# Query normalisation folded into the softmax exponent, and the inverse square root batched per sequence and moved to GpSimd, in the local-attention projection

A Trainium2 kernel in Tile, reviewed for correctness before it was run.

## The reference

~~~python
import numpy as np
import jax
import jax.numpy as jnp
def _softmax(x, axis=-1):
    return jax.nn.softmax(x, axis=axis)
def _gelu(x):
    return jax.nn.gelu(x, approximate=True)
def _silu(x):
    return jax.nn.silu(x)
def _sigmoid(x):
    return jax.nn.sigmoid(x)
def _layernorm(x, axis=-1, eps=1e-05):
    m = jnp.mean(x, axis=axis, keepdims=True)
    v = jnp.var(x, axis=axis, keepdims=True)
    return (x - m) / jnp.sqrt(v + eps)
def _scatter_add(tgt, idx, src, axis=0):
    return tgt.at[idx].add(src)
def _segment_sum(src, seg, n):
    return jax.ops.segment_sum(src, seg, n)
kernel_name = 'mk_flamingo_gated_d1_seqx_r8_77eb4d'
def setup_inputs(seed: int=0):
    np.random.seed(seed)
    _w = jnp.asarray
    def _rec_inputs():
        import jax
        import jax.numpy as jnp
        _rk = jax.random.key(seed)
        x = 7.22e-05 + 1 * jax.random.normal(jax.random.fold_in(_rk, 1), (8, 256, 128), jnp.float32)
        _lenS = 256 - jax.random.randint(jax.random.fold_in(_rk, 7), (8,), 0, max(1, 256 // 4) + 1, jnp.int32)
        _lenS2 = 256 - jax.random.randint(jax.random.fold_in(_rk, 8), (8,), 0, max(1, 256 // 4) + 1, jnp.int32)
        _ctx_1024P = jax.random.normal(jax.random.fold_in(_rk, 11), (8, 16, 128), jnp.float32)
        _ctx_1024c = jax.random.dirichlet(jax.random.fold_in(_rk, 511), 0.3 * jnp.ones((16,), jnp.float32), (8, 256))
        _ctx_1024t = jnp.einsum('bsk,bkd->bsd', _ctx_1024c, _ctx_1024P)
        _ctx_1024t = _ctx_1024t * jax.lax.rsqrt(jnp.mean(jnp.square(_ctx_1024t)) + 1e-12) * 0.953939
        ctx_1024 = 4.13588e-05 + 0.999923 * (_ctx_1024t + 0.3 * jax.random.normal(jax.random.fold_in(_rk, 611), (8, 256, 128), jnp.float32))
        _g = jax.random.normal(jax.random.fold_in(_rk, 9001), (2, 1), jnp.float32)
        _g = jnp.sign(_g) * jnp.maximum(jnp.abs(_g), 1.0) + (_g == 0) * 1.0
        g_xattn = _g[0]
        g_ffn = _g[1]
        return (x, ctx_1024, g_xattn, g_ffn)
    x, ctx_1024, g_xattn, g_ffn = _rec_inputs()
    def _L0_xattn_setup():
        import jax, jax.numpy as jnp
        import numpy as np
        H = 16
        D_MODEL = 128
        D_K = D_MODEL // H
        def _split_heads(x, B, T):
            return x.reshape(B, T, H, D_K).transpose(0, 2, 1, 3)
        key = jax.random.key(seed)
        ks = jax.random.split(key, 11)
        B, T = (4, 256)
        s = 1.0 / np.sqrt(D_MODEL)
        inp = {'query': jax.random.normal(ks[0], (B, T, D_MODEL), jnp.float32), 'key': jax.random.normal(ks[1], (B, T, D_MODEL), jnp.float32), 'value': jax.random.normal(ks[2], (B, T, D_MODEL), jnp.float32), 'Wq': jax.random.normal(ks[3], (D_MODEL, D_MODEL), jnp.float32) * s, 'bq': jnp.zeros((D_MODEL,), jnp.float32), 'Wk': jax.random.normal(ks[4], (D_MODEL, D_MODEL), jnp.float32) * s, 'bk': jnp.zeros((D_MODEL,), jnp.float32), 'Wv': jax.random.normal(ks[5], (D_MODEL, D_MODEL), jnp.float32) * s, 'bv': jnp.zeros((D_MODEL,), jnp.float32), 'Wo': jax.random.normal(ks[6], (D_MODEL, D_MODEL), jnp.float32) * s, 'bo': jnp.zeros((D_MODEL,), jnp.float32)}
        return inp
    _L0_xattn_all = _L0_xattn_setup()
    _L0_xattn_in = {k: v for k, v in _L0_xattn_all.items() if k in ('Wq', 'bq', 'Wk', 'bk', 'Wv', 'bv', 'Wo', 'bo')}
    del _L0_xattn_all
    def _L0_ffn_setup():
        import jax, jax.numpy as jnp
        import numpy as np
        DIM = 128
        DEPTH = 6
        HEADS = 16
        DIM_HEAD = 64
        WINDOW = 32
        INNER = HEADS * DIM_HEAD
        DIM_INNER = int(DIM * 4 * 2 / 3)
        QK_SCALE = 8.0
        def shift_tokens(t):
            a, s = jnp.split(t, 2, -1)
            s = jnp.pad(s, ((0, 0), (1, 0), (0, 0)))[:, :-1]
            return jnp.concatenate([a, s], -1)
        def l2norm(t):
            return t / jnp.maximum(jnp.linalg.norm(t, axis=-1, keepdims=True), 1e-12)
        def rotate_half(x):
            x1, x2 = jnp.split(x, 2, -1)
            return jnp.concatenate([-x2, x1], -1)
        def rotary_tables(n):
            half = jnp.arange(0, DIM_HEAD, 2, dtype=jnp.float32)
            inv_freq = 1.0 / 10000.0 ** (half / DIM_HEAD)
            t = jnp.arange(n, dtype=jnp.float32)
            freqs = t[:, None] * inv_freq[None, :]
            freqs = jnp.concatenate([freqs, freqs], -1)
            base_scale = (half + 0.4 * DIM_HEAD) / (1.4 * DIM_HEAD)
            power = (t - n // 2) / (WINDOW // 2)
            scale = base_scale[None, :] ** power[:, None]
            scale = jnp.concatenate([scale, scale], -1)
            return (freqs, scale)
        def local_attention(q, k, v):
            b, h, n, d = q.shape
            w = WINDOW
            nw = n // w
            bq = q.reshape(b, h, nw, w, d)
            bk = k.reshape(b, h, nw, w, d)
            bv = v.reshape(b, h, nw, w, d)
            def look(t):
                p = jnp.pad(t, ((0, 0), (0, 0), (1, 0), (0, 0), (0, 0)))
                return jnp.concatenate([p[:, :, :nw], p[:, :, 1:]], axis=3)
            bk2, bv2 = (look(bk), look(bv))
            seq = jnp.arange(n).reshape(nw, w)
            seq_p = jnp.pad(seq, ((1, 0), (0, 0)), constant_values=-1)
            jt = jnp.concatenate([seq_p[:nw], seq_p[1:]], axis=1)
            it = seq[:, :, None]
            jb = jt[:, None, :]
            mask = (it < jb) | (it > jb + w) | (jb == -1)
            sim = jnp.einsum('bhwie,bhwje->bhwij', bq, bk2) * QK_SCALE
            sim = jnp.where(mask, -jnp.finfo(sim.dtype).max, sim)
            attn = jax.nn.softmax(sim, -1)
            out = jnp.einsum('bhwij,bhwje->bhwie', attn, bv2)
            return out.reshape(b, h, n, d)
        def attn_layer(x, Wqkv, qs, ksc, Wo):
            b, n, _ = x.shape
            qkv = x @ Wqkv
            q, k, v = jnp.split(qkv, 3, -1)
            sh = lambda t: t.reshape(b, n, HEADS, DIM_HEAD).transpose(0, 2, 1, 3)
            q, k, v = (sh(q), sh(k), sh(v))
            q = l2norm(q) * qs
            k = l2norm(k) * ksc
            freqs, scale = rotary_tables(n)
            cos, sin = (jnp.cos(freqs), jnp.sin(freqs))
            q = q * cos * scale + rotate_half(q) * sin * scale
            inv = 1.0 / scale
            k = k * cos * inv + rotate_half(k) * sin * inv
            out = local_attention(q, k, v)
            out = out.transpose(0, 2, 1, 3).reshape(b, n, INNER)
            return out @ Wo
        def ffn_layer(x, g, bln, W1, b1, W2, b2):
            mu = x.mean(-1, keepdims=True)
            var = ((x - mu) ** 2).mean(-1, keepdims=True)
            xn = (x - mu) / jnp.sqrt(var + 1e-05) * g + bln
            hg = xn @ W1 + b1
            a, gate = jnp.split(hg, 2, -1)
            return a * jax.nn.gelu(gate, approximate=False) @ W2 + b2
        key = jax.random.key(seed)
        ks = jax.random.split(key, 8)
        B, N = (2, 256)
        init = lambda k, shape: jax.random.normal(k, shape, jnp.float32) * 0.02
        return {'x': jax.random.normal(ks[0], (B, N, DIM), jnp.float32), 'Wqkv': init(ks[1], (DEPTH, DIM, 3 * INNER)), 'q_scale': jnp.ones((DEPTH, DIM_HEAD), jnp.float32), 'k_scale': jnp.ones((DEPTH, DIM_HEAD), jnp.float32), 'Wo': init(ks[2], (DEPTH, INNER, DIM)), 'ln_g': jnp.ones((DEPTH, DIM), jnp.float32), 'ln_b': jnp.zeros((DEPTH, DIM), jnp.float32), 'W1': init(ks[3], (DEPTH, DIM, 2 * DIM_INNER)), 'b1': jnp.zeros((DEPTH, 2 * DIM_INNER), jnp.float32), 'W2': init(ks[4], (DEPTH, DIM_INNER, DIM)), 'b2': jnp.zeros((DEPTH, DIM), jnp.float32)}
    _L0_ffn_all = _L0_ffn_setup()
    _L0_ffn_in = {k: v for k, v in _L0_ffn_all.items() if k in ('Wqkv', 'q_scale', 'k_scale', 'Wo', 'ln_g', 'ln_b', 'W1', 'b1', 'W2', 'b2')}
    del _L0_ffn_all
    return {'x': x, 'ctx_1024': ctx_1024, 'g_xattn': g_xattn, 'g_ffn': g_ffn, 'L0_xattn_Wq': _L0_xattn_in['Wq'], 'L0_xattn_bq': _L0_xattn_in['bq'], 'L0_xattn_Wk': _L0_xattn_in['Wk'], 'L0_xattn_bk': _L0_xattn_in['bk'], 'L0_xattn_Wv': _L0_xattn_in['Wv'], 'L0_xattn_bv': _L0_xattn_in['bv'], 'L0_xattn_Wo': _L0_xattn_in['Wo'], 'L0_xattn_bo': _L0_xattn_in['bo'], 'L0_ffn_Wqkv': _L0_ffn_in['Wqkv'], 'L0_ffn_q_scale': _L0_ffn_in['q_scale'], 'L0_ffn_k_scale': _L0_ffn_in['k_scale'], 'L0_ffn_Wo': _L0_ffn_in['Wo'], 'L0_ffn_ln_g': _L0_ffn_in['ln_g'], 'L0_ffn_ln_b': _L0_ffn_in['ln_b'], 'L0_ffn_W1': _L0_ffn_in['W1'], 'L0_ffn_b1': _L0_ffn_in['b1'], 'L0_ffn_W2': _L0_ffn_in['W2'], 'L0_ffn_b2': _L0_ffn_in['b2']}
def reference(x, ctx_1024, g_xattn, g_ffn, L0_xattn_Wq, L0_xattn_bq, L0_xattn_Wk, L0_xattn_bk, L0_xattn_Wv, L0_xattn_bv, L0_xattn_Wo, L0_xattn_bo, L0_ffn_Wqkv, L0_ffn_q_scale, L0_ffn_k_scale, L0_ffn_Wo, L0_ffn_ln_g, L0_ffn_ln_b, L0_ffn_W1, L0_ffn_b1, L0_ffn_W2, L0_ffn_b2):
    import jax
    import jax.numpy as jnp
    def _L0_xattn_ref(query, key, value, Wq, bq, Wk, bk, Wv, bv, Wo, bo):
        import jax, jax.numpy as jnp
        import numpy as np
        H = 16
        D_MODEL = 128
        D_K = D_MODEL // H
        def _split_heads(x, B, T):
            return x.reshape(B, T, H, D_K).transpose(0, 2, 1, 3)
        B, T, _ = query.shape
        q = _split_heads(query @ Wq.T + bq, B, T)
        k = _split_heads(key @ Wk.T + bk, B, key.shape[1])
        v = _split_heads(value @ Wv.T + bv, B, value.shape[1])
        scores = jnp.einsum('bhqd,bhkd->bhqk', q, k) / jnp.sqrt(jnp.float32(D_K)).astype(q.dtype)
        weights = jax.nn.softmax(scores, axis=-1)
        x = jnp.einsum('bhqk,bhkd->bhqd', weights, v)
        x = x.transpose(0, 2, 1, 3).reshape(B, T, H * D_K)
        return x @ Wo.T + bo
    def _L0_ffn_ref(x, Wqkv, q_scale, k_scale, Wo, ln_g, ln_b, W1, b1, W2, b2):
        import jax, jax.numpy as jnp
        import numpy as np
        DIM = 128
        DEPTH = 6
        HEADS = 16
        DIM_HEAD = 64
        WINDOW = 32
        INNER = HEADS * DIM_HEAD
        DIM_INNER = int(DIM * 4 * 2 / 3)
        QK_SCALE = 8.0
        def shift_tokens(t):
            a, s = jnp.split(t, 2, -1)
            s = jnp.pad(s, ((0, 0), (1, 0), (0, 0)))[:, :-1]
            return jnp.concatenate([a, s], -1)
        def l2norm(t):
            return t / jnp.maximum(jnp.linalg.norm(t, axis=-1, keepdims=True), 1e-12)
        def rotate_half(x):
            x1, x2 = jnp.split(x, 2, -1)
            return jnp.concatenate([-x2, x1], -1)
        def rotary_tables(n):
            half = jnp.arange(0, DIM_HEAD, 2, dtype=jnp.float32)
            inv_freq = 1.0 / 10000.0 ** (half / DIM_HEAD)
            t = jnp.arange(n, dtype=jnp.float32)
            freqs = t[:, None] * inv_freq[None, :]
            freqs = jnp.concatenate([freqs, freqs], -1)
            base_scale = (half + 0.4 * DIM_HEAD) / (1.4 * DIM_HEAD)
            power = (t - n // 2) / (WINDOW // 2)
            scale = base_scale[None, :] ** power[:, None]
            scale = jnp.concatenate([scale, scale], -1)
            return (freqs, scale)
        def local_attention(q, k, v):
            b, h, n, d = q.shape
            w = WINDOW
            nw = n // w
            bq = q.reshape(b, h, nw, w, d)
            bk = k.reshape(b, h, nw, w, d)
            bv = v.reshape(b, h, nw, w, d)
            def look(t):
                p = jnp.pad(t, ((0, 0), (0, 0), (1, 0), (0, 0), (0, 0)))
                return jnp.concatenate([p[:, :, :nw], p[:, :, 1:]], axis=3)
            bk2, bv2 = (look(bk), look(bv))
            seq = jnp.arange(n).reshape(nw, w)
            seq_p = jnp.pad(seq, ((1, 0), (0, 0)), constant_values=-1)
            jt = jnp.concatenate([seq_p[:nw], seq_p[1:]], axis=1)
            it = seq[:, :, None]
            jb = jt[:, None, :]
            mask = (it < jb) | (it > jb + w) | (jb == -1)
            sim = jnp.einsum('bhwie,bhwje->bhwij', bq, bk2) * QK_SCALE
            sim = jnp.where(mask, -jnp.finfo(sim.dtype).max, sim)
            attn = jax.nn.softmax(sim, -1)
            out = jnp.einsum('bhwij,bhwje->bhwie', attn, bv2)
            return out.reshape(b, h, n, d)
        def attn_layer(x, Wqkv, qs, ksc, Wo):
            b, n, _ = x.shape
            qkv = x @ Wqkv
            q, k, v = jnp.split(qkv, 3, -1)
            sh = lambda t: t.reshape(b, n, HEADS, DIM_HEAD).transpose(0, 2, 1, 3)
            q, k, v = (sh(q), sh(k), sh(v))
            q = l2norm(q) * qs
            k = l2norm(k) * ksc
            freqs, scale = rotary_tables(n)
            cos, sin = (jnp.cos(freqs), jnp.sin(freqs))
            q = q * cos * scale + rotate_half(q) * sin * scale
            inv = 1.0 / scale
            k = k * cos * inv + rotate_half(k) * sin * inv
            out = local_attention(q, k, v)
            out = out.transpose(0, 2, 1, 3).reshape(b, n, INNER)
            return out @ Wo
        def ffn_layer(x, g, bln, W1, b1, W2, b2):
            mu = x.mean(-1, keepdims=True)
            var = ((x - mu) ** 2).mean(-1, keepdims=True)
            xn = (x - mu) / jnp.sqrt(var + 1e-05) * g + bln
            hg = xn @ W1 + b1
            a, gate = jnp.split(hg, 2, -1)
            return a * jax.nn.gelu(gate, approximate=False) @ W2 + b2
        for i in range(DEPTH):
            x = attn_layer(shift_tokens(x), Wqkv[i], q_scale[i], k_scale[i], Wo[i]) + x
            x = ffn_layer(shift_tokens(x), ln_g[i], ln_b[i], W1[i], b1[i], W2[i], b2[i]) + x
        return x
    x = x + jnp.tanh(g_xattn[0]) * _L0_xattn_ref(_layernorm(x, axis=-1), ctx_1024, ctx_1024, L0_xattn_Wq, L0_xattn_bq, L0_xattn_Wk, L0_xattn_bk, L0_xattn_Wv, L0_xattn_bv, L0_xattn_Wo, L0_xattn_bo)
    x = x + jnp.tanh(g_ffn[0]) * _L0_ffn_ref(_layernorm(x, axis=-1), L0_ffn_Wqkv, L0_ffn_q_scale, L0_ffn_k_scale, L0_ffn_Wo, L0_ffn_ln_g, L0_ffn_ln_b, L0_ffn_W1, L0_ffn_b1, L0_ffn_W2, L0_ffn_b2)
    return x
_drawn_inputs = setup_inputs
def setup_inputs(seed=0):
    import zlib
    import numpy as np
    out = dict(_drawn_inputs(seed))
    spreads = {'L0_xattn_bq': (0.0, 0.449),
     'L0_xattn_bk': (0.0, 0.8),
     'L0_xattn_bv': (0.0, 0.1),
     'L0_xattn_bo': (0.0, 0.1),
     'L0_ffn_q_scale': (1.0, 0.2),
     'L0_ffn_k_scale': (1.0, 0.2),
     'L0_ffn_ln_g': (1.0, 0.6),
     'L0_ffn_ln_b': (0.0, 0.745),
     'L0_ffn_b1': (0.0, 0.1),
     'L0_ffn_b2': (0.0, 0.1)}
    factors = {}
    for name, (base, spread) in spreads.items():
        noise = np.random.default_rng([zlib.crc32(name.encode()), seed]).standard_normal(out[name].shape)
        drawn = base * np.exp(spread * noise) if base else spread * noise
        out[name] = jnp.asarray(drawn.astype(out[name].dtype))
    for name, factor in factors.items():
        out[name] = (out[name] * factor).astype(out[name].dtype)
    return out
~~~

## The kernel before

This version passed the check below.

~~~python
from contextlib import ExitStack
import numpy as np
import concourse.bass as bass
import concourse.tile as tile
from concourse import mybir
from concourse.masks import make_identity
from concourse._compat import with_exitstack
F32 = mybir.dt.float32
BF16 = mybir.dt.bfloat16
I32 = mybir.dt.int32
AF = mybir.ActivationFunctionType
ALU = mybir.AluOpType
AX = mybir.AxisListType
PSUM = bass.MemoryType.PSUM
P = 128
B, T, D = 8, 256, 128
NT = T // P
XH, XD = 16, 8
DEPTH, HEADS, DH, WIN = 6, 16, 64, 32
INNER = HEADS * DH
NPAIR = HEADS // 2
FF = int(D * 4 * 2 / 3)
FCH = [(0, 128), (128, 128), (256, FF - 256)]
EPS = 1e-5
MASKED = -1e30
@with_exitstack
def tile_gated_block(ctx: ExitStack, tc: tile.TileContext, a: dict, out: bass.AP):
    nc = tc.nc
    const = ctx.enter_context(tc.tile_pool(name="const", bufs=1))
    state = ctx.enter_context(tc.tile_pool(name="state", bufs=1))
    wpool = ctx.enter_context(tc.tile_pool(name="weights", bufs=2))
    small = ctx.enter_context(tc.tile_pool(name="small", bufs=4))
    ident = const.tile([P, P], F32, name="ident")
    make_identity(nc, ident)
    ident_b = const.tile([P, P], BF16, name="ident_b")
    nc.vector.tensor_copy(ident_b, ident)
    half_neg = const.tile([P, 4], F32, name="half_neg")
    nc.gpsimd.memset(half_neg, -0.5)
    gate = {}
    for n in ("g_xattn", "g_ffn"):
        raw = const.tile([P, 1], F32, name=f"raw_{n}")
        nc.gpsimd.dma_start(raw, a[n].partition_broadcast(P))
        gate[n] = const.tile([P, 1], F32, name=f"tanh_{n}")
        nc.scalar.activation(gate[n], raw, AF.Tanh)
    def load_const(name, shape, src, dtype=F32):
        t = const.tile(shape, dtype, name=name)
        nc.gpsimd.dma_start(t, src)
        return t
    rope = {
        n: load_const(n, [P, NT, DH], a[n].rearrange("(t p) d -> p t d", p=P))
        for n in ("c_cos_q", "c_sin_q", "c_cos_k", "c_sin_k")
    }
    mask = load_const("mask", [P, WIN + P], a["c_mask"], BF16)
    mask_own = const.tile([P, 4, P], BF16, name="mask_own")
    mask_ext = const.tile([P, 3, WIN + P], BF16, name="mask_ext")
    for i in range(4):
        nc.vector.tensor_copy(mask_own[:, i, :], mask[:, WIN:])
    for i in range(3):
        nc.vector.tensor_copy(mask_ext[:, i, :], mask)
    qk_scale = {
        n: load_const(n, [P, DEPTH, DH], a[f"L0_ffn_{n}"].partition_broadcast(P))
        for n in ("q_scale", "k_scale")
    }
    with nc.allow_non_contiguous_dma(reason="small vectors onto partitions"):
        ln_g = load_const("ln_g", [P, DEPTH], a["L0_ffn_ln_g"].rearrange("l p -> p l"))
        ln_b = load_const("ln_b", [P, DEPTH], a["L0_ffn_ln_b"].rearrange("l p -> p l"))
        b2 = load_const("b2", [P, DEPTH], a["L0_ffn_b2"].rearrange("l p -> p l"))
        b1 = const.tile([P, 2, 3, DEPTH], F32, name="b1")
        for s in range(2):
            for c, (o, n) in enumerate(FCH):
                nc.gpsimd.dma_start(
                    b1[:n, s, c, :],
                    a["L0_ffn_b1"][:, s * FF + o : s * FF + o + n].rearrange("l p -> p l"),
                )
    x1 = [state.tile([P, NT, D], F32, name=f"x1_{b}") for b in range(B)]
    st = [state.tile([P, T + 1], F32, name=f"st_{b}") for b in range(B)]
    for b in range(B):
        nc.gpsimd.memset(st[b][64:, 0:1], 0.0)
    def inverse_sqrt(x, least):
        x = x.rearrange("p i h -> p (i h)")
        y = small.tile([P, 2 * HEADS], F32, tag="rn", name="rn")
        t = small.tile([P, 2 * HEADS], F32, tag="rn_t", name="rn_t")
        nc.vector.tensor_scalar(x, x, least, None, ALU.max)
        yi = y.bitcast(I32)
        nc.vector.tensor_scalar(yi, x.bitcast(I32), 1, None, ALU.logical_shift_right)
        nc.vector.tensor_scalar(yi, yi, -1.0, float(0x5F3759DF), ALU.mult, ALU.add)
        for _ in range(3):
            nc.vector.tensor_tensor(t, x, y, ALU.mult)
            nc.vector.scalar_tensor_tensor(t, t, -0.5, y, ALU.mult, ALU.mult)
            nc.vector.scalar_tensor_tensor(y, t, 1.5, y, ALU.add, ALU.mult)
        return y.rearrange("p (i h) -> p i h", i=2)
    def layer_norm(dst, srcs, tag):
        n = len(srcs)
        mv = small.tile([P, n, 2], F32, tag=f"mv{tag}", name="mv")
        for i, s in enumerate(srcs):
            stats = small.tile([P, 6], F32, tag="stats", name="stats")
            nc.vector.bn_stats(stats, s)
            nc.vector.bn_aggr(mv[:, i, :], stats)
        rstd = small.tile([P, n], F32, tag=f"rstd{tag}", name="rstd")
        nc.vector.tensor_scalar(rstd, mv[:, :, 1], EPS, None, ALU.add)
        nc.gpsimd.tensor_tensor(rstd, rstd, half_neg[:, :n], ALU.pow)
        for i, s in enumerate(srcs):
            nc.vector.tensor_scalar(
                dst[:, i, :], s, mv[:, i, 0:1], rstd[:, i : i + 1], ALU.subtract, ALU.mult
            )
    def load_layer(l):
        w = {}
        w["qkv"] = wpool.tile([P, 3 * INNER], F32, tag="qkv", name="w_qkv")
        for i in range(3):
            nc.sync.dma_start(
                w["qkv"][:, i * INNER : (i + 1) * INNER],
                a["L0_ffn_Wqkv"][l][:, i * INNER : (i + 1) * INNER],
            )
        w["o"] = wpool.tile([P, NPAIR, D], F32, tag="o", name="w_o")
        nc.sync.dma_start(w["o"], a["L0_ffn_Wo"][l].rearrange("(c p) d -> p c d", p=P))
        w["1"] = wpool.tile([P, 2 * FF], F32, tag="w1", name="w_1")
        nc.sync.dma_start(w["1"], a["L0_ffn_W1"][l])
        w["2"] = wpool.tile([P, 3, D], F32, tag="w2", name="w_2")
        for c, (o, n) in enumerate(FCH):
            nc.sync.dma_start(w["2"][:n, c, :], a["L0_ffn_W2"][l][o : o + n, :])
        for s in ("q", "k"):
            sc = qk_scale[f"{s}_scale"][:, l : l + 1, :]
            for n in ("cos", "sin"):
                w[n + s] = wpool.tile([P, NT, DH], F32, tag=n + s, name=n + s)
            nc.gpsimd.tensor_tensor(
                w["cos" + s], rope[f"c_cos_{s}"], sc.to_broadcast([P, NT, DH]), ALU.mult
            )
            for lo, hi in ((0, 32), (32, 0)):
                nc.gpsimd.tensor_tensor(
                    w["sin" + s][:, :, lo : lo + 32],
                    rope[f"c_sin_{s}"][:, :, lo : lo + 32],
                    sc[:, :, hi : hi + 32].to_broadcast([P, NT, 32]),
                    ALU.mult,
                )
        return w
    with ExitStack() as c1:
        xc = c1.enter_context(tc.tile_pool(name="x_const", bufs=1))
        io = c1.enter_context(tc.tile_pool(name="x_io", bufs=2))
        wk = c1.enter_context(tc.tile_pool(name="x_work", bufs=2))
        pp = c1.enter_context(tc.tile_pool(name="x_probs", bufs=4))
        ps_s = c1.enter_context(tc.tile_pool(name="x_ps_s", bufs=3, space=PSUM))
        ps_t = c1.enter_context(tc.tile_pool(name="x_ps_t", bufs=2, space=PSUM))
        ps_o = c1.enter_context(tc.tile_pool(name="x_ps_o", bufs=1, space=PSUM))
        ps_m = c1.enter_context(tc.tile_pool(name="x_ps_m", bufs=2, space=PSUM))
        w_nat = {}
        for n in ("Wq", "Wk", "Wv", "Wo"):
            w_nat[n] = xc.tile([P, D], F32, name=f"nat_{n}")
            nc.sync.dma_start(w_nat[n], a[f"L0_xattn_{n}"])
        bias_pad = {}
        for n in ("bq", "bk"):
            bias_pad[n] = xc.tile([P, 4], F32, name=f"pad_{n}")
            nc.vector.memset(bias_pad[n], 0.0)
            src = a[f"L0_xattn_{n}"].rearrange("(g j i) -> j i g", j=4, i=XD)
            for j in range(4):
                nc.gpsimd.dma_start(bias_pad[n][32 * j : 32 * j + XD, :], src[j])
        bias_row = {}
        for n in ("bv", "bo"):
            bias_row[n] = xc.tile([P, D], F32, name=f"row_{n}")
            nc.gpsimd.dma_start(bias_row[n], a[f"L0_xattn_{n}"].partition_broadcast(P))
        w_t = {}
        for n in ("Wq", "Wk", "Wv", "Wo"):
            pt = ps_m.tile([P, D], F32, tag="m", name="pw")
            nc.tensor.transpose(pt, w_nat[n], ident)
            if n in ("Wq", "Wk"):
                w_t[n] = xc.tile([P, 4, 4, 32], F32, name=f"t_{n}")
                nc.vector.memset(w_t[n], 0.0)
                nc.vector.tensor_copy(
                    w_t[n][:, :, :, 0:XD], pt.rearrange("p (g j i) -> p g j i", g=4, j=4)
                )
            else:
                w_t[n] = xc.tile([P, D], F32, name=f"t_{n}")
                nc.vector.tensor_copy(w_t[n], pt)
        for b in range(B):
            xin = io.tile([P, NT, D], F32, tag="xin", name="xin")
            cin = io.tile([P, NT, D], F32, tag="cin", name="cin")
            nc.sync.dma_start(xin, a["x"][b].rearrange("(t p) d -> p t d", p=P))
            nc.sync.dma_start(cin, a["ctx_1024"][b].rearrange("(t p) d -> p t d", p=P))
            if b == 0:
                w = load_layer(0)
            y = wk.tile([P, NT, D], F32, tag="y", name="y")
            layer_norm(y, [xin[:, t, :] for t in range(NT)], "x")
            act_t = {}
            for n, src in (("y", y), ("c", cin)):
                pt = ps_m.tile([P, T], F32, tag="m", name="pt")
                for t in range(NT):
                    nc.tensor.transpose(pt[:, t * P : (t + 1) * P], src[:, t, :], ident)
                act_t[n] = wk.tile([P, T], F32, tag=f"{n}T", name=f"{n}T")
                nc.scalar.copy(act_t[n], pt)
            qT = wk.tile([P, 4, T], F32, tag="qT", name="qT")
            kT = wk.tile([P, 4, T], F32, tag="kT", name="kT")
            for g2 in range(2):
                for dst, wn, src, bias in (
                    (qT, "Wq", "y", "bq"),
                    (kT, "Wk", "c", "bk"),
                ):
                    pm = ps_m.tile([P, 2, T], F32, tag="m", name="pm")
                    for i in range(2):
                        g = 2 * g2 + i
                        nc.tensor.matmul(
                            pm[:, i, :],
                            w_t[wn][:, g].rearrange("p j i -> p (j i)"),
                            act_t[src],
                            start=True,
                            stop=True,
                        )
                    for i in range(2):
                        g = 2 * g2 + i
                        if dst is qT:
                            nc.vector.tensor_scalar(
                                qT[:, g, :], pm[:, i, :], bias_pad[bias][:, g : g + 1],
                                XD ** -0.5, ALU.add, ALU.mult,
                            )
                        else:
                            nc.vector.tensor_scalar(
                                kT[:, g, :], pm[:, i, :], bias_pad[bias][:, g : g + 1],
                                None, ALU.add,
                            )
            v = wk.tile([P, NT, D], F32, tag="v", name="v")
            pm = ps_m.tile([P, NT, D], F32, tag="m", name="pv")
            for t in range(NT):
                nc.tensor.matmul(
                    pm[:, t, :], act_t["c"][:, t * P : (t + 1) * P], w_t["Wv"],
                    start=True, stop=True,
                )
            nc.vector.tensor_tensor(
                v, pm, bias_row["bv"].unsqueeze(1).to_broadcast([P, NT, D]), ALU.add
            )
            y2 = wk.tile([P, NT, D], F32, tag="y2", name="y2")
            for t in range(NT):
                nmax = small.tile([P, 4, 4], F32, tag="x_nmax", name="nmax")
                sums = small.tile([P, 4, 4], F32, tag="x_sums", name="sums")
                po = ps_o.tile([P, XH, XD], F32, tag="o", name="po")
                def scores(g0, j):
                    pss = ps_s.tile([P, 2, T], F32, tag="s", name="pss")
                    for i in range(2):
                        nc.tensor.matmul(
                            pss[:, i, :],
                            qT[32 * j : 32 * j + XD, g0 + i, t * P : (t + 1) * P],
                            kT[32 * j : 32 * j + XD, g0 + i, :],
                            start=True,
                            stop=True,
                        )
                    nc.vector.tensor_reduce(
                        nmax[:, g0 : g0 + 2, j], pss, AX.X, ALU.max, negate=True
                    )
                    pr = pp.tile([P, 2, T], F32, tag="pr", name="pr")
                    for i in range(2):
                        nc.scalar.activation(
                            pr[:, i, :], pss[:, i, :], AF.Exp,
                            bias=nmax[:, g0 + i, j : j + 1],
                            accum_out=sums[:, g0 + i, j : j + 1],
                        )
                    return pr
                def values(g0, j, pr, on_act):
                    ptr = ps_t.tile([P, 2, NT, P], F32, tag="t", name="ptr")
                    for i in range(2):
                        for kt in range(NT):
                            nc.tensor.transpose(
                                ptr[:, i, kt, :], pr[:, i, kt * P : (kt + 1) * P], ident
                            )
                    prT = pp.tile([P, 2, NT, P], F32, tag="prT", name="prT")
                    if on_act:
                        nc.scalar.copy(prT, ptr)
                    else:
                        nc.vector.tensor_copy(prT, ptr)
                    for i in range(2):
                        h = 4 * (g0 + i) + j
                        for kt in range(NT):
                            nc.tensor.matmul(
                                po[:, h, :], prT[:, i, kt, :],
                                v[:, kt, h * XD : (h + 1) * XD],
                                start=(kt == 0), stop=(kt == NT - 1),
                            )
                order = [(g0, j) for g0 in (0, 2) for j in range(4)]
                pend = []
                for n, (g0, j) in enumerate(order):
                    pend.append((g0, j, scores(g0, j), n % 4 == 0))
                    if len(pend) > 2:
                        values(*pend.pop(0))
                for p in pend:
                    values(*p)
                rs = small.tile([P, XH], F32, tag="x_rs", name="rs")
                nc.vector.reciprocal(rs, sums.rearrange("p g j -> p (g j)"))
                o = wk.tile([P, XH, XD], F32, tag="o", name="o")
                nc.vector.tensor_tensor(
                    o, po, rs.unsqueeze(2).to_broadcast([P, XH, XD]), ALU.mult
                )
                pt = ps_m.tile([P, P], F32, tag="m", name="pot")
                nc.tensor.transpose(pt, o.rearrange("p h d -> p (h d)"), ident)
                oT = wk.tile([P, P], F32, tag="oT", name="oT")
                nc.scalar.copy(oT, pt)
                pm = ps_m.tile([P, D], F32, tag="m", name="pout")
                nc.tensor.matmul(pm, oT, w_t["Wo"], start=True, stop=True)
                att = wk.tile([P, D], F32, tag="att", name="att")
                nc.vector.tensor_tensor(att, pm, bias_row["bo"], ALU.add)
                nc.vector.scalar_tensor_tensor(
                    x1[b][:, t, :], att, gate["g_xattn"], xin[:, t, :], ALU.mult, ALU.add
                )
            layer_norm(y2, [x1[b][:, t, :] for t in range(NT)], "x")
            pt = ps_m.tile([P, T], F32, tag="m", name="pst")
            for t in range(NT):
                nc.tensor.transpose(pt[:, t * P : (t + 1) * P], y2[:, t, :], ident)
            nc.vector.tensor_copy(st[b][0:64, 0:T], pt[0:64, :])
            nc.vector.tensor_copy(st[b][64:128, 1 : T + 1], pt[64:128, :])
    wk = ctx.enter_context(tc.tile_pool(name="work", bufs=2))
    tmp = ctx.enter_context(tc.tile_pool(name="tmp", bufs=2))
    pp = ctx.enter_context(tc.tile_pool(name="probs", bufs=3))
    ps_p = ctx.enter_context(tc.tile_pool(name="ps_p", bufs=2, space=PSUM))
    ps_s = ctx.enter_context(tc.tile_pool(name="ps_s", bufs=2, space=PSUM))
    ps_m = ctx.enter_context(tc.tile_pool(name="ps_m", bufs=2, space=PSUM))
    prT0 = state.tile([P, HEADS, P + WIN], F32, name="prT0")
    prT1 = state.tile([P, HEADS, P], F32, name="prT1")
    nc.gpsimd.memset(prT0[: P - WIN, :, P:], 0.0)
    def add_to_stream(b, pm, bias=None):
        for lo, c in ((0, 0), (64, 1)):
            s = st[b][lo : lo + 64, c : c + T]
            if bias is None:
                nc.vector.tensor_tensor(s, pm[lo : lo + 64, :], s, ALU.add)
            else:
                nc.vector.scalar_tensor_tensor(
                    s, pm[lo : lo + 64, :], bias[lo : lo + 64, :], s, ALU.add, ALU.add
                )
    def project(b, t, w, qT, kT, v):
        xs = st[b][:, t * P : (t + 1) * P]
        ss = small.tile([P, 2, HEADS], F32, tag="ss", name="ss")
        rot = []
        for i, s in enumerate(("q", "k")):
            sq = tmp.tile([P, HEADS, DH], F32, tag="sq", name="sq", bufs=1)
            u = tmp.tile([P, HEADS, DH], F32, tag="u", name="u", bufs=3)
            r = tmp.tile([P, HEADS, DH], F32, tag="r", name="r")
            for c in range(2):
                o = i * INNER + c * 512
                hs = slice(c * 8, (c + 1) * 8)
                pj = ps_p.tile([P, 8, DH], F32, tag="pj", name="pj")
                nc.tensor.matmul(pj, xs, w["qkv"][:, o : o + 512], start=True, stop=True)
                nc.scalar.activation(sq[:, hs, :], pj, AF.Square)
                nc.vector.tensor_tensor(
                    u[:, hs, :], pj, w["cos" + s][:, t : t + 1, :].to_broadcast([P, 8, DH]),
                    ALU.mult,
                )
                swapped = pj.rearrange("p h (two d) -> p h two d", two=2)[:, :, ::-1, :]
                nc.vector.tensor_tensor(
                    r[:, hs, :].rearrange("p h (two d) -> p h two d", two=2), swapped,
                    w["sin" + s][:, t : t + 1, :]
                    .rearrange("p o (two d) -> p o two d", two=2)
                    .to_broadcast([P, 8, 2, DH // 2]),
                    ALU.mult,
                )
            nc.vector.tensor_reduce(ss[:, i, :], sq, AX.X, ALU.add)
            nc.gpsimd.tensor_tensor(u, u, r, ALU.add)
            rot.append(u)
        for c in range(2):
            o = 2 * INNER + c * 512
            pj = ps_p.tile([P, 512], F32, tag="pj", name="pv")
            nc.tensor.matmul(pj, xs, w["qkv"][:, o : o + 512], start=True, stop=True)
            nc.scalar.copy(v[:, t, c * 512 : (c + 1) * 512], pj)
        rn = inverse_sqrt(ss, 1e-24)
        for i, (eng, dst) in enumerate(((nc.vector, qT), (nc.vector, kT))):
            u = rot[i]
            eng.tensor_tensor(
                u, u, rn[:, i, :].unsqueeze(2).to_broadcast([P, HEADS, DH]), ALU.mult
            )
            uf = u.rearrange("p h d -> p (h d)")
            for c4 in range(2):
                pt = ps_m.tile([P, 4, P], F32, tag="m", name="pqt")
                for c in range(4):
                    cc = c4 * 4 + c
                    nc.tensor.transpose(pt[:, c, :], uf[:, cc * P : (cc + 1) * P], ident)
                nc.scalar.copy(dst[:, c4 * 4 : c4 * 4 + 4, t * P : (t + 1) * P], pt)
    GROUPS = ([(0, 4), (4, 4)], [(0, 3), (3, 3), (6, 2)])
    def columns(t):
        return {
            2 * (g0 + i) + par: 2 * g0 + par * n + i
            for g0, n in GROUPS[t]
            for par in range(2)
            for i in range(n)
        }
    def attend(t, qT, kT):
        nk = P if t == 0 else P + WIN
        k0 = 0 if t == 0 else P - WIN
        msk = mask_own if t == 0 else mask_ext
        nmax = small.tile([P, HEADS], F32, tag="nmax", name="nmax")
        sums = small.tile([P, HEADS], F32, tag="sums", name="sums")
        rs = small.tile([P, HEADS], F32, tag="rs", name="rs")
        def scores(g0, n):
            sl = slice(2 * g0, 2 * g0 + 2 * n)
            pss = ps_s.tile([P, 2, 512], F32, tag="s", name="pss")
            pss = pss[:, :, : n * nk].rearrange("p a (h k) -> p a h k", k=nk)
            for par in range(2):
                nc.tensor.matmul(pss[:, par], ident_b, msk[:, :n, :], start=True, stop=False)
            for i in range(n):
                for par in range(2):
                    nc.tensor.matmul(
                        pss[:, par, i, :],
                        qT[par * DH : (par + 1) * DH, g0 + i, t * P : (t + 1) * P],
                        kT[par * DH : (par + 1) * DH, g0 + i, k0 : k0 + nk],
                        start=False,
                        stop=(i == n - 1),
                    )
            nc.vector.tensor_reduce(
                nmax[:, sl].rearrange("p (a h) -> p a h", a=2), pss, AX.X, ALU.max, negate=True
            )
            pr = pp.tile([P, 8 * P], F32, tag="pr", name="pr")
            pr = pr[:, : 2 * n * nk].rearrange("p (c k) -> p c k", k=nk)
            for par in range(2):
                for i in range(n):
                    c = par * n + i
                    nc.scalar.activation(
                        pr[:, c, :], pss[:, par, i, :], AF.Exp,
                        bias=nmax[:, 2 * g0 + c : 2 * g0 + c + 1],
                        accum_out=sums[:, 2 * g0 + c : 2 * g0 + c + 1],
                    )
            nc.vector.reciprocal(rs[:, sl], sums[:, sl])
            nc.gpsimd.tensor_tensor(
                pr, pr, rs[:, sl].unsqueeze(2).to_broadcast([P, 2 * n, nk]), ALU.mult
            )
            return pr
        def transposed(g0, n, pr):
            for par in range(2):
                c0 = 2 * g0 + par * n
                pt = ps_m.tile([P, 4, P], F32, tag="m", name="ppt")
                for i in range(n):
                    nc.tensor.transpose(pt[:, i, :], pr[:, par * n + i, nk - P :], ident)
                dst = prT1 if t else prT0
                nc.vector.tensor_copy(dst[:, c0 : c0 + n, :P], pt[:, :n, :])
            if t:
                where = columns(0)
                for par in range(2):
                    for i in range(n):
                        at = where[2 * (g0 + i) + par]
                        if i and at == last + 1:
                            run += 1
                        else:
                            if i:
                                corner(par * n + i - run, last - run + 1, run, pr)
                            run = 1
                        last = at
                    corner(par * n + n - run, last - run + 1, run, pr)
        def corner(c, at, n, pr):
            nc.vector.transpose(
                prT0[P - WIN :, at : at + n, P:], pr[:WIN, c : c + n, :WIN]
            )
        pend = []
        for g in GROUPS[t]:
            pend.append((*g, scores(*g)))
            if len(pend) > 1:
                transposed(*pend.pop(0))
        for p in pend:
            transposed(*p)
    def attention(b, w):
        qT = wk.tile([P, NPAIR, T], F32, tag="qT", name="qT")
        kT = wk.tile([P, NPAIR, T], F32, tag="kT", name="kT")
        v = wk.tile([P, NT, INNER], F32, tag="v", name="v")
        oT = wk.tile([P, NPAIR, T], F32, tag="oT", name="oT", bufs=1)
        for t in range(NT):
            project(b, t, w, qT, kT, v)
        yield
        for t in range(NT):
            attend(t, qT, kT)
        col0, col1 = columns(0), columns(1)
        for c2 in range(NPAIR // 2):
            po = ps_m.tile([P, 2, T], F32, tag="m", name="po")
            for c in range(2):
                pair = 2 * c2 + c
                for kt in range(NT):
                    for par in range(2):
                        h = 2 * pair + par
                        o = po[par * DH : (par + 1) * DH, c, :]
                        nc.tensor.matmul(
                            o[:, P:] if kt else o[:, : P + WIN],
                            v[:, kt, h * DH : (h + 1) * DH],
                            prT1[:, col1[h], :] if kt else prT0[:, col0[h], :],
                            start=(kt == 0), stop=(kt == NT - 1), skip_group_check=True,
                        )
            nc.scalar.copy(oT[:, 2 * c2 : 2 * c2 + 2, :], po)
        pm = ps_m.tile([P, T], F32, tag="m", name="pwo")
        for c in range(NPAIR):
            nc.tensor.matmul(
                pm, w["o"][:, c, :], oT[:, c, :], start=(c == 0), stop=(c == NPAIR - 1)
            )
        add_to_stream(b, pm)
        yield
    def feed_forward(b0, l, w):
        tiles = [(b0 + i, t) for i in range(2) for t in range(NT)]
        n = len(tiles)
        px = ps_m.tile([P, n, P], F32, tag="m", name="px")
        for i, (b, t) in enumerate(tiles):
            nc.tensor.transpose(px[:, i, :], st[b][:, t * P : (t + 1) * P], ident)
        xn = wk.tile([P, n, D], F32, tag="xn", name="xn", bufs=1)
        layer_norm(xn, [px[:, i, :] for i in range(n)], "f")
        px = ps_m.tile([P, n, P], F32, tag="m", name="pxt")
        for i in range(n):
            nc.tensor.transpose(px[:, i, :], xn[:, i, :], ident)
        xnT = wk.tile([P, n * P], F32, tag="xnT", name="xnT")
        nc.vector.tensor_scalar(
            xnT, px.rearrange("p n t -> p (n t)"), ln_g[:, l : l + 1], ln_b[:, l : l + 1],
            ALU.mult, ALU.add,
        )
        hid = wk.tile([P, 3, n * P], F32, tag="hid", name="hid", bufs=1)
        for c, (o, m) in enumerate(FCH):
            ps = ps_s.tile([P, 2, n * P], F32, tag="s", name="pga")
            pg, pa = ps[:, 0, :], ps[:, 1, :]
            nc.tensor.matmul(
                pg[:m], w["1"][:, FF + o : FF + o + m], xnT, start=True, stop=True
            )
            gl = tmp.tile([P, n * P], F32, tag="gl", name="gl")
            nc.scalar.activation(gl[:m], pg[:m], AF.Gelu, bias=b1[:m, 1, c, l : l + 1])
            nc.tensor.matmul(pa[:m], w["1"][:, o : o + m], xnT, start=True, stop=True)
            nc.vector.scalar_tensor_tensor(
                hid[:m, c, :], pa[:m], b1[:m, 0, c, l : l + 1], gl[:m], ALU.add, ALU.mult
            )
        pm = ps_m.tile([P, n * P], F32, tag="m", name="pw2")
        for c, (o, m) in enumerate(FCH):
            nc.tensor.matmul(
                pm, w["2"][:m, c, :], hid[:m, c, :], start=(c == 0), stop=(c == 2)
            )
        for i in range(2):
            add_to_stream(b0 + i, pm[:, i * T : (i + 1) * T], b2[:, l : l + 1])
    for l in range(DEPTH):
        w_next = load_layer(l + 1) if l + 1 < DEPTH else None
        seqs = [attention(b, w) for b in range(B)]
        for b in range(B + 1):
            if b < B:
                next(seqs[b])
            if b > 0:
                next(seqs[b - 1])
        for b0 in range(0, B, 2):
            feed_forward(b0, l, w)
        w = w_next
    for b in range(B):
        res = wk.tile([P, NT, D], F32, tag="res", name="res")
        for lo, c in ((0, 0), (64, 1)):
            pt = ps_m.tile([P, NT, 64], F32, tag="m", name="pres")
            for t in range(NT):
                nc.tensor.transpose(
                    pt[:, t, :],
                    st[b][lo : lo + 64, t * P + c : (t + 1) * P + c],
                    ident[lo : lo + 64, lo : lo + 64],
                )
            nc.vector.scalar_tensor_tensor(
                res[:, :, lo : lo + 64], pt, gate["g_ffn"], x1[b][:, :, lo : lo + 64],
                ALU.mult, ALU.add,
            )
        nc.sync.dma_start(out[b].rearrange("(t p) d -> p t d", p=P), res)
def _constants():
    f = np.float32
    half = np.arange(0, DH, 2, dtype=f)
    inv_freq = f(1.0) / f(10000.0) ** (half / f(DH))
    t = np.arange(T, dtype=f)
    freqs = t[:, None] * inv_freq[None, :]
    freqs = np.concatenate([freqs, freqs], -1)
    base = (half + f(0.4 * DH)) / f(1.4 * DH)
    power = (t - f(T // 2)) / f(WIN // 2)
    scale = base[None, :] ** power[:, None]
    scale = np.concatenate([scale, scale], -1)
    cos, sin = np.cos(freqs), np.sin(freqs)
    sin = np.concatenate([-sin[:, : DH // 2], sin[:, DH // 2 :]], -1)
    qk = f(8.0)
    i, j = np.arange(P)[:, None], np.arange(P + WIN)[None, :] - WIN
    win = i // WIN * WIN
    seen = (j <= i) & (j >= i - WIN) & (j >= win - WIN)
    mask = np.where(seen, f(0.0), f(MASKED)).astype(mybir.dt.np(BF16))
    return {
        "c_cos_q": (cos * scale * qk).astype(f),
        "c_sin_q": (sin * scale * qk).astype(f),
        "c_cos_k": (cos / scale).astype(f),
        "c_sin_k": (sin / scale).astype(f),
        "c_mask": mask,
    }
def kernel(**inputs):
    import concourse.bacc as bacc
    from concourse.bass_utils import run_bass_kernel_spmd
    arrays = {n: np.ascontiguousarray(v) for n, v in inputs.items()}
    arrays.update(_constants())
    nc = bacc.Bacc("TRN2", target_bir_lowering=False, num_devices=1)
    aps = {
        n: nc.dram_tensor(f"in_{n}", v.shape, mybir.dt.from_np(v.dtype), kind="ExternalInput").ap()
        for n, v in arrays.items()
    }
    out = nc.dram_tensor("out", (B, T, D), F32, kind="ExternalOutput").ap()
    with tile.TileContext(nc) as tc:
        tile_gated_block(tc, aps, out)
    r = run_bass_kernel_spmd(nc, [{f"in_{n}": v for n, v in arrays.items()}], core_ids=[0])
    return r.results[0]["out"]
~~~

## The change

The projection no longer normalises the rotated queries before transposing them. The raw queries go straight to `qT`, and the inverse query norms are applied later as the per-partition `scale` of the softmax exponent, with the negated row maximum scaled to match. Sums of squares for both token tiles and for q and k are gathered into one `ss` tile, so a single inverse square root serves a whole sequence, and its Newton steps run on GpSimd. This takes work off VectorE and lets query transposes start before any norm is known.

~~~diff
--- before.py
+++ after.py
@@ -75,21 +75,23 @@
     x1 = [state.tile([P, NT, D], F32, name=f"x1_{b}") for b in range(B)]
     st = [state.tile([P, T + 1], F32, name=f"st_{b}") for b in range(B)]
     for b in range(B):
         nc.gpsimd.memset(st[b][64:, 0:1], 0.0)
-    def inverse_sqrt(x, least):
-        x = x.rearrange("p i h -> p (i h)")
-        y = small.tile([P, 2 * HEADS], F32, tag="rn", name="rn")
-        t = small.tile([P, 2 * HEADS], F32, tag="rn_t", name="rn_t")
+    def inverse_sqrt(x, least, n):
+        y = small.tile([P, n], F32, tag="rn", name="rn")
+        t = small.tile([P, n], F32, tag="rn_t", name="rn_t")
+        xh = small.tile([P, n], F32, tag="rn_x", name="rn_x")
         nc.vector.tensor_scalar(x, x, least, None, ALU.max)
+        nc.vector.tensor_scalar(xh, x, -0.5, None, ALU.mult)
         yi = y.bitcast(I32)
         nc.vector.tensor_scalar(yi, x.bitcast(I32), 1, None, ALU.logical_shift_right)
         nc.vector.tensor_scalar(yi, yi, -1.0, float(0x5F3759DF), ALU.mult, ALU.add)
         for _ in range(3):
-            nc.vector.tensor_tensor(t, x, y, ALU.mult)
-            nc.vector.scalar_tensor_tensor(t, t, -0.5, y, ALU.mult, ALU.mult)
-            nc.vector.scalar_tensor_tensor(y, t, 1.5, y, ALU.add, ALU.mult)
-        return y.rearrange("p (i h) -> p i h", i=2)
+            nc.gpsimd.tensor_tensor(t, xh, y, ALU.mult)
+            nc.gpsimd.tensor_tensor(t, t, y, ALU.mult)
+            nc.gpsimd.tensor_scalar(t, t, 1.5, None, ALU.add)
+            nc.gpsimd.tensor_tensor(y, y, t, ALU.mult)
+        return y
     def layer_norm(dst, srcs, tag):
         n = len(srcs)
         mv = small.tile([P, n, 2], F32, tag=f"mv{tag}", name="mv")
         for i, s in enumerate(srcs):
@@ -319,64 +321,71 @@
             else:
                 nc.vector.scalar_tensor_tensor(
                     s, pm[lo : lo + 64, :], bias[lo : lo + 64, :], s, ALU.add, ALU.add
                 )
-    def project(b, t, w, qT, kT, v):
-        xs = st[b][:, t * P : (t + 1) * P]
-        ss = small.tile([P, 2, HEADS], F32, tag="ss", name="ss")
-        rot = []
-        for i, s in enumerate(("q", "k")):
-            sq = tmp.tile([P, HEADS, DH], F32, tag="sq", name="sq", bufs=1)
-            u = tmp.tile([P, HEADS, DH], F32, tag="u", name="u", bufs=3)
-            r = tmp.tile([P, HEADS, DH], F32, tag="r", name="r")
-            for c in range(2):
-                o = i * INNER + c * 512
-                hs = slice(c * 8, (c + 1) * 8)
-                pj = ps_p.tile([P, 8, DH], F32, tag="pj", name="pj")
-                nc.tensor.matmul(pj, xs, w["qkv"][:, o : o + 512], start=True, stop=True)
-                nc.scalar.activation(sq[:, hs, :], pj, AF.Square)
-                nc.vector.tensor_tensor(
-                    u[:, hs, :], pj, w["cos" + s][:, t : t + 1, :].to_broadcast([P, 8, DH]),
-                    ALU.mult,
-                )
-                swapped = pj.rearrange("p h (two d) -> p h two d", two=2)[:, :, ::-1, :]
-                nc.vector.tensor_tensor(
-                    r[:, hs, :].rearrange("p h (two d) -> p h two d", two=2), swapped,
-                    w["sin" + s][:, t : t + 1, :]
-                    .rearrange("p o (two d) -> p o two d", two=2)
-                    .to_broadcast([P, 8, 2, DH // 2]),
-                    ALU.mult,
-                )
-            nc.vector.tensor_reduce(ss[:, i, :], sq, AX.X, ALU.add)
-            nc.gpsimd.tensor_tensor(u, u, r, ALU.add)
-            rot.append(u)
-        for c in range(2):
-            o = 2 * INNER + c * 512
-            pj = ps_p.tile([P, 512], F32, tag="pj", name="pv")
-            nc.tensor.matmul(pj, xs, w["qkv"][:, o : o + 512], start=True, stop=True)
-            nc.scalar.copy(v[:, t, c * 512 : (c + 1) * 512], pj)
-        rn = inverse_sqrt(ss, 1e-24)
-        for i, (eng, dst) in enumerate(((nc.vector, qT), (nc.vector, kT))):
-            u = rot[i]
-            eng.tensor_tensor(
-                u, u, rn[:, i, :].unsqueeze(2).to_broadcast([P, HEADS, DH]), ALU.mult
-            )
+    def project(b, w, qT, kT, v):
+        ss = small.tile([P, NT, 2, HEADS], F32, tag="ss", name="ss")
+        def transposed(u, dst, t):
             uf = u.rearrange("p h d -> p (h d)")
             for c4 in range(2):
                 pt = ps_m.tile([P, 4, P], F32, tag="m", name="pqt")
                 for c in range(4):
                     cc = c4 * 4 + c
                     nc.tensor.transpose(pt[:, c, :], uf[:, cc * P : (cc + 1) * P], ident)
                 nc.scalar.copy(dst[:, c4 * 4 : c4 * 4 + 4, t * P : (t + 1) * P], pt)
+        keys = []
+        for t in range(NT):
+            xs = st[b][:, t * P : (t + 1) * P]
+            for i, s in ((1, "k"), (0, "q")):
+                sq = tmp.tile([P, HEADS, DH], F32, tag="sq", name="sq", bufs=1)
+                u = tmp.tile([P, HEADS, DH], F32, tag="u" + s, name="u" + s)
+                r = tmp.tile([P, HEADS, DH], F32, tag="r", name="r")
+                for c in range(2):
+                    o = i * INNER + c * 512
+                    hs = slice(c * 8, (c + 1) * 8)
+                    pj = ps_p.tile([P, 8, DH], F32, tag="pj", name="pj")
+                    nc.tensor.matmul(pj, xs, w["qkv"][:, o : o + 512], start=True, stop=True)
+                    nc.scalar.activation(sq[:, hs, :], pj, AF.Square)
+                    nc.vector.tensor_tensor(
+                        u[:, hs, :], pj,
+                        w["cos" + s][:, t : t + 1, :].to_broadcast([P, 8, DH]), ALU.mult,
+                    )
+                    swapped = pj.rearrange("p h (two d) -> p h two d", two=2)[:, :, ::-1, :]
+                    nc.vector.tensor_tensor(
+                        r[:, hs, :].rearrange("p h (two d) -> p h two d", two=2), swapped,
+                        w["sin" + s][:, t : t + 1, :]
+                        .rearrange("p o (two d) -> p o two d", two=2)
+                        .to_broadcast([P, 8, 2, DH // 2]),
+                        ALU.mult,
+                    )
+                nc.vector.tensor_reduce(ss[:, t, i, :], sq, AX.X, ALU.add)
+                nc.gpsimd.tensor_tensor(u, u, r, ALU.add)
+                if s == "q":
+                    transposed(u, qT, t)
+                else:
+                    keys.append(u)
+            for c in range(2):
+                o = 2 * INNER + c * 512
+                pj = ps_p.tile([P, 512], F32, tag="pj", name="pv")
+                nc.tensor.matmul(pj, xs, w["qkv"][:, o : o + 512], start=True, stop=True)
+                nc.scalar.copy(v[:, t, c * 512 : (c + 1) * 512], pj)
+        rn = inverse_sqrt(ss.rearrange("p t i h -> p (t i h)"), 1e-24, NT * 2 * HEADS)
+        rn = rn.rearrange("p (t i h) -> p t i h", t=NT, i=2)
+        for t, u in enumerate(keys):
+            nc.gpsimd.tensor_tensor(
+                u, u, rn[:, t, 1, :].unsqueeze(2).to_broadcast([P, HEADS, DH]), ALU.mult
+            )
+            transposed(u, kT, t)
+        return rn[:, :, 0, :]
     GROUPS = ([(0, 4), (4, 4)], [(0, 3), (3, 3), (6, 2)])
     def columns(t):
         return {
             2 * (g0 + i) + par: 2 * g0 + par * n + i
             for g0, n in GROUPS[t]
             for par in range(2)
             for i in range(n)
         }
-    def attend(t, qT, kT):
+    def attend(t, qT, kT, rq):
         nk = P if t == 0 else P + WIN
         k0 = 0 if t == 0 else P - WIN
         msk = mask_own if t == 0 else mask_ext
         nmax = small.tile([P, HEADS], F32, tag="nmax", name="nmax")
@@ -399,15 +408,21 @@
                     )
             nc.vector.tensor_reduce(
                 nmax[:, sl].rearrange("p (a h) -> p a h", a=2), pss, AX.X, ALU.max, negate=True
             )
+            rg = rq[:, t, 2 * g0 : 2 * g0 + 2 * n].rearrange("p (h a) -> p a h", a=2)
+            nc.gpsimd.tensor_tensor(
+                nmax[:, sl].rearrange("p (a h) -> p a h", a=2),
+                nmax[:, sl].rearrange("p (a h) -> p a h", a=2), rg, ALU.mult,
+            )
             pr = pp.tile([P, 8 * P], F32, tag="pr", name="pr")
             pr = pr[:, : 2 * n * nk].rearrange("p (c k) -> p c k", k=nk)
             for par in range(2):
                 for i in range(n):
                     c = par * n + i
                     nc.scalar.activation(
                         pr[:, c, :], pss[:, par, i, :], AF.Exp,
+                        scale=rg[:, par, i : i + 1],
                         bias=nmax[:, 2 * g0 + c : 2 * g0 + c + 1],
                         accum_out=sums[:, 2 * g0 + c : 2 * g0 + c + 1],
                     )
             nc.vector.reciprocal(rs[:, sl], sums[:, sl])
@@ -451,13 +466,12 @@
         qT = wk.tile([P, NPAIR, T], F32, tag="qT", name="qT")
         kT = wk.tile([P, NPAIR, T], F32, tag="kT", name="kT")
         v = wk.tile([P, NT, INNER], F32, tag="v", name="v")
         oT = wk.tile([P, NPAIR, T], F32, tag="oT", name="oT", bufs=1)
-        for t in range(NT):
-            project(b, t, w, qT, kT, v)
+        rq = project(b, w, qT, kT, v)
         yield
         for t in range(NT):
-            attend(t, qT, kT)
+            attend(t, qT, kT, rq)
         col0, col1 = columns(0), columns(1)
         for c2 in range(NPAIR // 2):
             po = ps_m.tile([P, 2, T], F32, tag="m", name="po")
             for c in range(2):
~~~

## The check

The check is the build for the chip, then a run in the instruction-level simulator with its race detector on. The run must end, and the outputs must be finite and agree with the reference within bounds. The ways it can end:

A. it passes
B. a data race: two accesses to the same memory (SBUF, PSUM or DRAM) that nothing orders, a PSUM bank conflict among them
C. a semaphore race: a wait that different increments can meet, or an increment or clear that is not ordered with a wait and can change what the wait sees
D. deadlock or hang: instructions wait on each other for ever, whether the build finds the cycle, the simulator stops, or the run times out
E. NaN or inf turns up in an output or on the way
F. wrong values: finite, but they differ from the reference by more than the check allows
G. a read of memory that was never written or still holds another tile's data, or an access out of bounds
H. the build refuses the kernel: no space, an operand or instruction that the hardware rules do not allow, or a check of the builder such as low-precision accumulation
I. the chip stops the program with an error

## The review, before the run

**SBUF space.** This deserves the least trust. `u` had three 4096-byte buffers; `uq` and `uk` now have two each, so `tmp` goes from 28672 to 32768 bytes. In `small`, `rn`, `rn_t` and `ss` double to 256 bytes and `rn_x` is new, which adds 2560 bytes over four buffers.

With each tile rounded up to 32 bytes per partition, the second phase holds:
- const 8608
- state 35072 (`prT0` and `prT1` included)
- weights 45440
- small 6272
- work 71680
- tmp 32768
- probs 12288

The total is 212128. The Trainium skill's SBUF page leaves about 208 KiB (212992) after the descriptor scratch, so about 860 bytes remain. A coarser rounding of 128 bytes per tile would overflow. The first phase needs only about 154 KB. PSUM is unchanged at 2 + 4 + 2 banks.

**Slots and deadlock.**
- `keys` holds two `uk` tiles until the norms exist, and `uk` has two buffers. The next `project` first writes `uk` after both have been multiplied and transposed.
- `uq` is finished within its trip.
- `rn` now lives across `yield` into `attend`. `project(b+1)` runs before `attend(b)`, so two are live against four buffers.
- `qT`, `kT` and `v` keep their earlier lifetimes of two each.
- In program order no tag needs more slots than it has, so no slot cycle appears.

**Ordering.** All new traffic is on pool tiles, so the framework sees it.
- VectorE writes the four slices `ss[:, t, i, :]`, then clamps the whole tile.
- VectorE writes the seed through `yi`, and GpSimd refines `y`.
- `nmax` is written by VectorE, rescaled in place by GpSimd, then read by ScalarE as `bias`.
- Each GpSimd operation reads and writes the same partitions, so no core reads another core's share.
- No GpSimd operand is in PSUM: `nmax`, `rg`, `u` and `rn` are all SBUF tiles.

**Indices.**
- The loop `((1, "k"), (0, "q"))` keeps `o = i * INNER`, so q still reads columns 0–1023 and k reads 1024–2047.
- `rn` is viewed as `p t i h`; keys take `rn[:, t, 1, :]` and the return value is `rn[:, :, 0, :]`.
- In `attend`, `"p (h a) -> p a h"` maps `rg[:, par, i]` to head `2*(g0+i)+par`. That matches the score at `pss[:, par, i, :]`.
- `nmax[:, sl]` is laid out `(a h)`, so column `2*g0 + par*n + i` receives the same head's factor. This also holds for the uneven groups (3, 3, 2) at t = 1.

**Numerics.**
- The norm is a positive factor per query and head, so it commutes with the rotation, the dot product and the row maximum. `exp(rq*s - rq*max)` is therefore the old softmax.
- The factor 8 remains in `c_cos_q` and `c_sin_q`.
- The mask is now scaled as well: -1e30 times `rq`. Weights of 0.02 over 128 inputs of about unit size give q elements near 0.23, a norm near 1.8 and `rq` near 0.55. Overflow would need `rq` above about 3e8. The masked exponent is about -5e29 and gives 0.
- Token 0 has half its shifted features zero, but its norm is not zero.
- Every row has its diagonal unmasked, so the maximum is a real score.
- The Newton form with `xh = -0.5*x` is `y*(1.5 - 0.5*x*y*y)`, as before, with three rounds. Even at the floor of 1e-24 its intermediates stay in range.
- Large rotary factors on q are matched by inverse factors on k. Delaying one fp32 multiplication changes only rounding.

**Instruction rules.** ScalarE accepts scale and bias as `[P, 1]` pointer operands together with the accumulator output (the Trainium skill, ScalarE activation tables). `rg[:, par, i : i + 1]` is such a column in fp32. GpSimd `tensor_scalar` with an immediate is ordinary elementwise work, and broadcast operands on GpSimd were already used for `rs`.

**Uninitialised reads.** All 64 columns of `ss` are written before the clamp, and every column of `rn` before use. The `prT0` corner handling is unchanged.

Chances: A 0.77, B 0.01, C 0.005, D 0.025, E 0.02, F 0.04, G 0.01, H 0.115, I 0.005.

Forecast: A

## The result

The version passed the check. It also gave the right result on a Trainium2 chip.

## An earlier try

An earlier version of this change was refused by the build:

~~~text
ValueError: I-3526: Engine Pool is invalid for TensorScalarPtr instruction. Must be DVE. A scalar_tensor_tensor runs only on the Vector engine (DVE), and the compiler refuses the program. Use nc.vector.scalar_tensor_tensor
  line 535, in tile_gated_block: next(seqs[b])
  line 467, in attention: rq = project(b, w, qT, kT, v)
  line 368, in project: rn = inverse_sqrt(ss.rearrange("p t i h -> p (t i h)"), 1e-24, NT * 2 * HEADS)
  line 88, in inverse_sqrt: nc.gpsimd.scalar_tensor_tensor(t, t, -0.5, y, ALU.mult, ALU.mult)
~~~

From that version to this one:

~~~diff
--- before.py
+++ after.py
@@ -79,14 +79,17 @@
     def inverse_sqrt(x, least, n):
         y = small.tile([P, n], F32, tag="rn", name="rn")
         t = small.tile([P, n], F32, tag="rn_t", name="rn_t")
+        xh = small.tile([P, n], F32, tag="rn_x", name="rn_x")
         nc.vector.tensor_scalar(x, x, least, None, ALU.max)
+        nc.vector.tensor_scalar(xh, x, -0.5, None, ALU.mult)
         yi = y.bitcast(I32)
         nc.vector.tensor_scalar(yi, x.bitcast(I32), 1, None, ALU.logical_shift_right)
         nc.vector.tensor_scalar(yi, yi, -1.0, float(0x5F3759DF), ALU.mult, ALU.add)
         for _ in range(3):
-            nc.gpsimd.tensor_tensor(t, x, y, ALU.mult)
-            nc.gpsimd.scalar_tensor_tensor(t, t, -0.5, y, ALU.mult, ALU.mult)
-            nc.gpsimd.scalar_tensor_tensor(y, t, 1.5, y, ALU.add, ALU.mult)
+            nc.gpsimd.tensor_tensor(t, xh, y, ALU.mult)
+            nc.gpsimd.tensor_tensor(t, t, y, ALU.mult)
+            nc.gpsimd.tensor_scalar(t, t, 1.5, None, ALU.add)
+            nc.gpsimd.tensor_tensor(y, y, t, ALU.mult)
         return y
     def layer_norm(dst, srcs, tag):
         n = len(srcs)
~~~

## Which parts matter

Each of these was run through the same check:

- the change without its part at lines 88 to 91 (from `nc.vector.tensor_tensor(t, x, y, ALU.mult)`) of the kernel before: was refused by the build ("ValueError: Input dims and shape must have the same length. input_dims = [["p"], ["t", "i", "h"]], input_shape = [128, 2, 32] /   line 595, in kernel: tile_gated_block(tc, aps, out) /   line 537, in tile_gated_block: next(seqs[b])")

## Why

The most delicate place is the move of the Newton steps to GpSimd, and the earlier try shows why. It issued `nc.gpsimd.scalar_tensor_tensor(t, t, -0.5, y, ALU.mult, ALU.mult)`, and the build refused it: "Engine Pool is invalid for TensorScalarPtr instruction. Must be DVE."

This version splits the step. VectorE prepares `xh` with `nc.vector.tensor_scalar(xh, x, -0.5, None, ALU.mult)`. GpSimd then forms `xh*y`, multiplies by `y`, adds 1.5 with `nc.gpsimd.tensor_scalar`, and multiplies into `y`. That is still `y*(1.5 - 0.5*x*y*y)`, and the build accepted both Pool forms.

The result shape is the second place. `inverse_sqrt` now ends in a plain `return y`, and `project` regroups it with `rn.rearrange("p (t i h) -> p t i h", t=NT, i=2)`. The run with the old loop and return line failed on this. The old `return y.rearrange("p (i h) -> p i h", i=2)` gives [128, 2, 32] for n = 64, as the message prints, and the caller's pattern wants two dims. That run stopped at the build, so it says nothing about whether the move to GpSimd is needed.

Buffer lifetimes are the third place.
- Both `uk` tiles stay live until `for t, u in enumerate(keys)`, because the norms need all of `ss`. The tag has two buffers, from `bufs=2` of `tmp`.
- With one buffer, the `uk` of t = 0 would be the holder. In code order the waiter, the first write of `uk` at t = 1, comes before the multiply and transposes that free the holder. That multiply needs `rn`, `rn` needs the q sums of t = 1, and those need `pj` slots that the blocked k products still hold. The wait would close on itself (not run).
- `rn` is read in `attend(b)` after `project(b+1)` has written its own, so two are live against the four buffers of `small`.

Order between engines comes from the framework, since every new operand is a pool tile. `nmax` goes from VectorE's reduction to the GpSimd product to ScalarE's `bias`. All GpSimd operands are in SBUF, while the scores in PSUM are read only by VectorE and ScalarE.

The values rest on two things. The norm is one positive factor per query and head, so `scale=rg[:, par, i : i + 1]` may carry it. And `"p (h a) -> p a h"` sends `rg[:, par, i]` to head 2*(g0+i)+par, the head in `pss[:, par, i, :]`. Reading the columns as `(a h)` would give finite wrong weights (not run). By the review's estimate of `rq` the scaled mask is near -5e29, which is finite and gives weight zero.

SBUF space by count is 212128 bytes per partition against about 212992. The build accepted it. One more 4096-byte buffer would pass that limit by the same count (not run). The evidence does not show the allocator's exact limit or rounding, nor whether the change is faster.

## On a chip

This version also gave the right result on a Trainium2 chip, so for this kernel correctness there was seen as well as simulated. Among what a simulator pass alone leaves open is real timing, including GpSimd work that overlaps VectorE: by the Trainium skill (SBUF page) the two share a port pair and one can block the other, and nothing shown measures that here.

## The review in hindsight

The forecast was right. The steps that decided it were the slot counts for `uk` and `rn`, the head mapping `2*(g0+i)+par` with the uneven groups, and the SBUF sum, which left about 860 bytes. The build's acceptance agrees with that sum.

One step was right but had thin support. The review closed the Pool instruction question with "GpSimd `tensor_scalar` with an immediate is ordinary elementwise work". The kernel before has no `nc.gpsimd.tensor_scalar` at all; its GpSimd arithmetic is `tensor_tensor` only. So no line of the kernel before supported that sentence. It turned out true, but the earlier try shows that moving a VectorE instruction to GpSimd is where this change had really been refused.

The place named as deserving the least trust was SBUF space. It was a fair worry by the numbers, but the engine of each new instruction deserved the same scrutiny. The numerics section covered the split Newton form and the scaled mask with estimated figures.

## What to carry to other kernels

When arithmetic moves from VectorE to GpSimd, check each instruction form and not only the operand's memory: the build refused `scalar_tensor_tensor` on Pool and took `tensor_tensor` and `tensor_scalar` with an immediate. When a helper's result shape changes, change its return line and every caller's view together, since leaving one behind was refused at the build. When a normalisation is deferred, count how many tiles of the deferred tag are live until it arrives.
